# A change to a kernel

A Trainium2 kernel in raw Bass. Each change is traced through the code before it is run; then its result is given, and at the end why.

## The inputs

From the reference program:

~~~python
kernel_name = 'mk_conv_attn_hybrid_d2_conv_nchw128_340f67'
~~~

The reference program's inputs, by name, type and shape:

~~~text
x: float32 [8, 128, 64, 64]
L0_conv_W_in: float32 [128, 512]
L0_conv_conv_w: float32 [256, 2]
L0_conv_conv_b: float32 [256]
L0_conv_W_x: float32 [256, 40]
L0_conv_W_dt: float32 [8, 256]
L0_conv_b_dt: float32 [256]
L0_conv_A_log: float32 [256, 16]
L0_conv_D: float32 [256]
L0_conv_W_out: float32 [256, 128]
L0_conv_gn_gamma: float32 [128]
L0_conv_gn_beta: float32 [128]
L1_attn_W1: float32 [256, 16]
L1_attn_b1: float32 [16]
L1_attn_w2: float32 [16, 1]
L1_attn_b2: float32 [1]
L1_ffn_gate_w: float32 [64, 128]
L1_ffn_gate_b: float32 [64]
L1_ffn_weight1: float32 [64, 129, 512]
L1_ffn_weight2: float32 [64, 513, 128]
~~~

## The kernel

This version passes the check below. Parts that the changes do not touch are left out, as marked.

~~~python
from contextlib import ExitStack
import concourse.bass as bass
from concourse import mybir
ALU = mybir.AluOpType
ACT = mybir.ActivationFunctionType
AX = mybir.AxisListType
F32 = mybir.dt.float32
C = 128
L = 4096
DI = 256
NS = 16
T = 1024
NCH = L // T
SUP = 2048
NA = 16
NE = 64
# ... lines 17 to 20 left out
NDX = 6
NG32 = DI // 8
# ... lines 23 to 27 left out
class Sem:
    def __init__(self, handle):
        self.h, self.n, self.at = handle, 0, {}
    def tick(self, key, step=1):
        self.n += step
        assert self.at.setdefault(key, self.n) == self.n, key
        return step
class Waits:
    def __init__(self, e):
        self.e, self.passed = e, {}
    def wait_ge(self, sem, key):
        value = sem.at[key] if key in sem.at or self.e is not COUNTING else 1
        if self.passed.get(sem, 0) < value:
            self.e.wait_ge(sem.h, value)
            self.passed[sem] = value
# ... lines 43 to 47 left out
    tensor_reduce = bn_stats = bn_aggr = reciprocal = max = match_replace = memset = affine_select = op
COUNTING = Counting()
# ... lines 50 to 56 stand in the diff
            ("SP", "xl xo go bo xr do eo B C rt rx v0 mvo nl to xs fs fl xn el t1o xto lgo gl Gx bias W")):
        for _op in _ops.split():
            ENGINE[_op] = _engine
    TOOK = {"x2": 0.7, "z2": 0.62, "d3": 1.1, "l1": 4.7, "q": 1.16, "t2a": 0.65, "G1a": 3.8, "avv": 0.72, "dnv": 0.75,
# ... lines 61 to 63 left out
            "e3v": 1.65, "e4a": 0.72, "e4v": 0.77, "G0": 4.6, "G1": 2.5, "G1b": 4.4, "G1c": 4.4, "G1d": 4.7,
            "G3v": 0.72, "G4": 0.5, "x1": 2.1, "z1": 1.05, "d1": 2.1, "d2": 1.05, "y": 2.1, "mo": 2.1, "g2": 0.3,
# ... lines 66 to 71 stand in the diff
    RANK = {"S": 0, "ex": 0, "F": 0, "avv": 0, "dnv": 0, "q": 1, "av": 1, "dn": 1, "y": 2, "T": 5, "T4": 5,
            "rt": 0, "rx": 0, "B": 0, "C": 0, "e0": 1, "e0v": 1, "e1": 1, "e1v": 1, "x3": 2, "z3": 2, "d1v": 2,
            "d2v": 2, "d2n": 2, "d4": 2, "k1": 2}
    LAND, STORE, LOAD, SEM = 9.5, 3.0, 4.0, 0.15
    def __init__(self, NB):
        self.NB = NB
        self.order, self.bank, self.uses = [], {}, [0] * 8
        self.misc, self.closer, self.sums = [5, 6, 7], {}, 0
        self.slot, self.slot_before, self.users, self.ring = {}, {}, [None] * NTH, 0
        self.half, self.half_before = [None, None], {}
        self.ex_before, self.ex_user = {}, [None, None]
        self.e_before, self.last_e = {}, [None, None, None]
        self.xn_use, self.xn_last = {}, []
        self.needs, self.ends, self.clock = {}, {}, dict.fromkeys(("ACT", "DVE", "PE", "SP"), 0.0)
        self.bank4 = None
        names = ["T", "F", "S", "ex", "av", "avv", "convl", "x1", "conv", "gate", "low", "soft", "out", "rt", "rx", "BC", "q",
                 "scan", "y", "v", "vl", "norm", "nl", "pro0", "pro1", "fl", "xn", "el", "ea", "eb", "side", "gl", "Gx", "W"]
        self.streams = {n: [] for n in names}
        for b in range(NB):
            for g in range(NCH):
                self.project(b, g)
            self.scan(b)
            self.norm(b)
        for b in range(NB):
            for I in (1, 0):
                self.attention(b, I)
                self.epilogue(b, I)
        for a in range(NB // 2):
            self.gate(a)
        self.add("W", "bias", after=[("e1v", NB - 1, 0, 3)])
        for gi in range(NW):
            self.add("W", "W", gi, after=[("Gx", NB // 2 - 1, 0), ("dn", NB - 1, 0, 7)])
        self.run()
        self.tail()
    def add(self, stream, op, *k, after=()):
        st = (op, *k)
        assert st not in self.needs, st
        self.needs[st] = [x if isinstance(x[1], (int, float)) and isinstance(x[0], tuple) else (x, self.SEM)
# ... lines 110 to 115 stand in the diff
        add, last = self.add, 2 * g + 1
        n = NCH * NG32
        gone, normed = [], b - 2 if b >= 2 and g == 0 else 0 if b == 1 and g == 1 else -1
        if normed >= 0:
            gone = [(op, normed, kk) for kk in T0_ORDER[6:] for op in ("p4g", "p4f")] + [
# ... lines 121 to 126 left out
        for s in (2 * g, 2 * g + 1):
# ... lines 128 to 149 left out
            add("low", "d1v", b, s, after=[("d1", b, s)] + (
                [("d2", *prev, 1), (("bo", *prev), self.STORE)] if has else []))
            two = (b, s - 2) if s > 1 else (b - 1, s + 6)
# ... lines 153 to 163 stand in the diff
        add("soft", "k1", b, last, after=[("l1", b, g)])
        add("soft", "do", b, last, after=[("k1", b, last)])
        add("soft", "eo", b, last, after=[("k1", b, last)])
# ... lines 167 to 174 left out
        add, n = self.add, NCH * NG32
# ... lines 176 to 216 left out
        add, NB = self.add, self.NB
# ... lines 218 to 251 left out
        add = self.add
# ... lines 253 to 281 left out
        add, m2 = self.add, jb % 2
# ... lines 283 to 292 left out
        pair, before = jb // 2, (b - 1, 0) if I else (b, 1)
# ... lines 294 to 307 left out
        add, n = self.add, 8 * (I + 1) - 1
# ... lines 309 to 331 left out
        add = lambda *x, **k: self.add("side", *x, **k)
# ... lines 333 to 350 left out
        self.bank[key] = (i, self.uses[i])
        self.uses[i] += 1
    def bank_for(self, st):
# ... lines 354 to 357 left out
        found = [self.emptied(i) for i in self.misc]
        found = [f for f in found if f]
        return min(found, key=lambda f: f[1]) if found else None
    def emptied(self, i):
# ... lines 362 to 365 left out
    def run(self):
        heads = {n: 0 for n in self.streams}
        left = sum(len(x) for x in self.streams.values())
        while left:
            found = {}
            for name, todo in self.streams.items():
                if heads[name] == len(todo):
                    continue
                st = todo[heads[name]]
                at = 0.0
                for dep, late in self.needs[st]:
                    if dep not in self.ends:
                        break
                    at = max(at, self.ends[dep] + late)
                else:
                    if st[0] in self.EMPTIES or st[0] == "y":
                        bank = self.bank_for(st)
# ... lines 383 to 389 stand in the diff
            engine = min(start, key=lambda e: start[e])
            able = [f for f in found[engine] if f[0] <= start[engine] + 0.01]
            _, _, name, st = min(able, key=lambda f: (f[1], f[0]))
# ... lines 393 to 396 left out
    def put(self, st, start):
# ... lines 398 to 401 left out
        if op in self.EMPTIES:
            i, _ = self.bank_for(st)
# ... lines 404 to 414 left out
    def took(self, op, *k):
        if op in ("T", "T4", "F", "S", "ex"):
            _, I, jb = k[:3]
            w = SUP - max(0, jb * 128 - I * SUP)
            return {"T": 0.19 + 0.000833 * w, "T4": 0.2 + 0.00333 * w, "F": 0.84 + 0.0021 * w, "S": 0.1 + 0.00205 * w,
                    "ex": 0.22 + 0.000833 * w}[op]
# ... lines 421 to 426 stand in the diff
    def slots(self, key, w):
        if w > 1024:
# ... lines 429 to 440 left out
    def tail(self):
        NB = self.NB
# ... lines 443 to 467 left out
def hybrid_kernel(nc, NB, x, W_in, conv_w, conv_b, W_x, W_dt, b_dt, A_log, D, W_out, gn_gamma, gn_beta,
                  W1, b1, w2, b2, gate_w, gate_b, we1, we2, out):
    ctx = ExitStack()
    with ctx:
        def sb(name, shape, dt=F32):
            return ctx.enter_context(nc.sbuf_tensor(name, shape, dt))
        TR = ctx.enter_context(nc.psum_tensor("banks", [128, 8, 512], F32))
        def dram(name, shape):
            return nc.dram_tensor(name, shape, F32, kind="Internal").ap()
# ... lines 477 to 484 left out
        ident = sb("ident", [128, 128])
# ... lines 486 to 489 left out
        Wx = sb("Wx", [128, 2, 40])
        Wdt = sb("Wdt", [128, DI])
        Wo = sb("Wo", [128, 4, C])
        sel = sb("sel", [128, 4, 32])
        W1f = sb("W1f", [128, 8, NA])
        W1g = sb("W1g", [128, 8, NA])
        w2b = sb("w2b", [128, 4, 32])
        gw = sb("gw", [128, NE])
        gmask = sb("gmask", [128, 4])
        rmask = sb("rmask", [128, 8])
        cb = sb("cb", [128, 2])
        cbh = sb("cbh", [128, 2])
        bdt = sb("bdt", [128, 2])
        Dv = sb("Dv", [128, 4])
        An = sb("An", [128, NG32])
        gam = sb("gam", [128, 2])
        b1r = sb("b1r", [128, 1])
        w2r = sb("w2r", [128, 1])
# ... lines 508 to 513 stand in the diff
            a = top[0]
            top[0] += n
            assert top[0] <= ARENA, top[0]
# ... lines 517 to 520 left out
        DXR = [cut(T) for _ in range(NDX)]
# ... lines 522 to 526 left out
        BC = cut(512)
        shared = top[0]
        TZ, XC = halves(cut(T)), halves(cut(T))
        EV, MV2 = cut(2 * T), cut(2 * T)
        E8, MB = ([halves(v[:, T * e:T * e + T]) for e in range(2)] for v in (EV, MV2))
# ... lines 532 to 538 left out
        TH = [cut(SUP) for _ in range(NTH)]
# ... lines 540 to 544 left out
        EPa = [cut(512) for _ in range(2)]
        EPb, EPd = cut(512), cut(512)
        ST = cut(NG32)
# ... lines 548 to 556 left out
        wxl = TH[3][:, 0:2 * 40].rearrange("p (k n) -> p k n", k=2)
        w1l = TH[4][:, 0:2 * NA].rearrange("p (k n) -> p k n", k=2)
        al = TH[5][:, 0:NG32]
# ... lines 560 to 566 left out
        PT = arena[:, 18432:18432 + NE * NB].rearrange("p (e b) -> p e b", b=NB)
# ... lines 568 to 580 left out
        plan = Plan(NB)
        ORDER, BANK = plan.order, plan.bank
        def S(name):
# ... lines 584 to 591 stand in the diff
            S(n) for n in ("pad_ve", "x_in", "xc_out", "gt_out", "bc_out", "xr_in"))
        dt_out, dx_out, b_in, mo_out, mo_in, t0x_in, t0_out, xn_out, f_out, xn_in, t0l_in, t1_out = (
            several(n) for n in ("dt_out", "dx_out", "b_in", "mo_out", "mo_in", "t0x_in", "t0_out", "xn_out", "f_out",
                                 "xn_in", "t0l_in", "t1_out"))
        dt_in, dx_in, f_in = several("dt_in", NDT), several("dx_in", NDX), several("f_in", 8)
        c_in, yg_in, x2_out, lg_out = (S(n) for n in ("c_in", "yg_in", "x2_out", "lg_out"))
        tanh, score, exped, masked, filled_th = (S(n) for n in ("tanh", "score", "exped", "masked", "th_filled"))
        xth, zth, soft_ac, ln_ac, decay, t0_ac = (S(n) for n in ("xth", "zth", "soft_ac", "ln_ac", "decay", "t0_ac"))
        tx_ve, soft_ve, dt_ve, u_ve, scan_ve, st_ve, cu_ve, gate_ve, mo_ve, gn_ve, t0_ve, f_ve = (
            S(n) for n in ("tx_ve", "soft_ve", "dt_ve", "u_ve", "scan_ve", "st_ve", "cu_ve", "gate_ve", "mo_ve",
                           "gn_ve", "t0_ve", "f_ve"))
        gn_po, ln_po, y_mm, t0_mm, t1_mm = (S(n) for n in ("gn_po", "ln_po", "y_mm", "t0_mm", "t1_mm"))
        bn_ve, g_ve, rd_ve, t1_ve = (S(n) for n in ("bn_ve", "g_ve", "rd_ve", "t1_ve"))
        lgl_in, xt_in, top_ve, gexp_ac = (
            S("lgl_in"), [S("xt_in0"), S("xt_in1")], S("top_ve"), S("gexp_ac"))
        bias_in, w_in, gelu_ac, oe_ve = (
            S("bias_in"), [S(f"w_in{i}") for i in range(NW)], S("gelu_ac"), S("oe_ve"))
# ... lines 609 to 627 left out
        def group(w):
            u, gg = w // 8, PERM[w % 8]
            return w // NG32, 8 * (u % 4) + gg, gg
        def dt_slot(b, w):
            return (b * NCH * NG32 + w) % NDT
        def dx_slot(b, w):
            return (b * NCH * NG32 + w) % NDX
# ... lines 635 to 645 left out
        def written(q_, *key):
            i, u = BANK[key]
            q_.wait_ge(filled[i], u + 1)
        def evacuated(q_, *key):
            i, u = BANK[key]
            q_.wait_ge(emptied[i], u + 1)
        def piece_before(b, t, back):
            return (b, t - back) if t >= back else (b - 1, t - back + 8)
        def shared_left(q_, b):
            if b + 1 < NB:
                s = 2 * plan.early(b + 1) - 1
                for x in (s - 1, s):
                    q_.wait_ge(dt_out[x % 2], (b + 1, x))
                    q_.wait_ge(dx_out[x % 2], (b + 1, x))
# ... lines 660 to 668 left out
        def tensor(e):
            q_ = Waits(e)
            def opened(key):
                i, u = BANK[key]
# ... lines 673 to 683 stand in the diff
                    t = e.transpose(TR[:, i, 128 * j:128 * j + 128], src[j], ident[:, :])
                t.then_inc(f.h, f.tick(u))
            for op, *k in ORDER:
# ... lines 687 to 695 left out
                elif op == "z1":
                    b, t, h = k
                    i, f, u = opened((op, *k))
# ... lines 699 to 704 stand in the diff
                    e.matmul(TR[0:40, i, :], Wx[:, 0, :], XC[:, 0, :], start=True, stop=False)
                    e.matmul(TR[0:40, i, :], Wx[:, 1, :], XC[:, 1, :], start=False, stop=True).then_inc(f.h, f.tick(u))
                elif op == "d2":
                    b, t, h = k
                    evacuated(q_, "d1", b, t)
                    i, f, u = opened((op, *k))
                    e.matmul(TR[:, i, :], Wdt[32:40, h * 128:h * 128 + 128], BC[32:40, :], start=True,
# ... lines 712 to 717 stand in the diff
                        for w in (2 * p, 2 * p + 1):
                            _, _, gg = group(w)
# ... lines 720 to 863 left out
                elif op in ("H", "O"):
# ... lines 865 to 881 left out
                    if go >= 0:
# ... lines 883 to 894 left out
                        e.transpose(TR[:, i, 0:128], OR, ident[:, :]).then_inc(f.h, f.tick(u))
# ... lines 896 to 901 left out
                elif op == "oe":
# ... lines 903 to 905 left out
                    e.transpose(TR[:, i, 0:128], acc[:, 2 * a * NE:2 * a * NE + 2 * NE],
                                ident[:, :]).then_inc(f.h, f.tick(u))
                elif op == "fo":
# ... lines 909 to 911 left out
                    for c in range(8):
                        i, f, u = opened(("fo", b, c))
                        e.matmul(TR[:, i, :], OE[lo:lo + NE, 128 * (b // 2):128 * (b // 2) + 128],
                                 MTs[b // 2][lo:lo + NE, chunk(c)], start=True, stop=True).then_inc(f.h, f.tick(u))
        def vector(e):
            q_ = Waits(e)
            def full(key):
# ... lines 919 to 952 stand in the diff
                    v = e.bn_stats(B4[n][:, j, :], TR[:, i, 128 * j:128 * j + 128])
                v.then_inc(bn_ve.h, bn_ve.tick((*key, "s")))
# ... lines 955 to 958 left out
            def normed(key, n, dst):
# ... lines 960 to 964 left out
                v.then_inc(emptied[i].h, emptied[i].tick(u + 1))
            for op, *k in ORDER:
                if op == "x0":
                    b = k[0]
                    if b:
                        written(q_, "z1", b - 1, 7, 1)
                    e.memset(XS[:, 0:1], 0.0).then_inc(pad_ve.h, pad_ve.tick(b))
# ... lines 972 to 980 stand in the diff
                elif op == "z3":
                    b, t, h = k
                    i, f, u = full(("z1", *k))
# ... lines 984 to 989 stand in the diff
                    if t or b:
                        q_.wait_ge(bc_out, piece_before(b, t, 1))
                    e.tensor_copy(BC[0:40, :], TR[0:40, i, :]).then_inc(f.h, f.tick(u))
                elif op == "d2v":
                    b, t, h = k
                    i, f, u = full(("d2", *k))
                    if t > 1 or b:
                        q_.wait_ge(dt_out[t % 2], piece_before(b, t, 2))
# ... lines 998 to 1001 left out
                elif op == "d2n":
                    b, t = k
                    s = t % 2
                    if t > 1 or b:
                        q_.wait_ge(dx_out[s], piece_before(b, t, 2))
                    for h in range(2):
                        evacuated(q_, "d2", *k, h)
                    e.tensor_scalar(MB[s], E8[s], 0.0, None, ALU.max).then_inc(soft_ve.h, soft_ve.tick((*k, "max")))
                    q_.wait_ge(soft_ve, (*k, "max"))
                    e.scalar_tensor_tensor(out=E8[s], in0=MB[s], scalar=-2.0, in1=E8[s], op0=ALU.mult,
                                           op1=ALU.add).then_inc(soft_ve.h, soft_ve.tick((*k, "neg")))
# ... lines 1013 to 1023 stand in the diff
                elif op == "k1":
                    b, t = k
                    s = t % 2
                    q_.wait_ge(ln_ac, (b, t // 2))
                    e.tensor_tensor(E8[s], E8[s], MB[s], ALU.add).then_inc(dt_ve.h, dt_ve.tick((*k, "dt")))
# ... lines 1029 to 1031 left out
                    e.tensor_tensor(MB[s], XC if s else TZ, E8[s], ALU.mult).then_inc(dt_ve.h, dt_ve.tick(tuple(k)))
                elif op == "u":
                    b, w = k
                    c, _, _ = group(w)
# ... lines 1036 to 1038 left out
                    e.tensor_tensor(DXR[x], DXR[x], BR[c % 2], ALU.mult).then_inc(u_ve.h, u_ve.tick(tuple(k)))
                elif op == "h":
                    b, w = k
                    c, g, _ = group(w)
                    x = dx_slot(b, w)
                    q_.wait_ge(u_ve, tuple(k))
                    q_.wait_ge(decay, tuple(k))
                    if c:
                        q_.wait_ge(st_ve, (b, w - NG32))
                    e.tensor_tensor_scan(DXR[x], DTR[dt_slot(b, w)], DXR[x], ST[:, g:g + 1] if c else 0.0,
                                         ALU.mult, ALU.add).then_inc(scan_ve.h, scan_ve.tick(tuple(k)))
                elif op == "k":
                    b, w = k
                    _, g, _ = group(w)
                    q_.wait_ge(scan_ve, tuple(k))
                    e.tensor_copy(ST[:, g:g + 1], DXR[dx_slot(b, w)][:, T - 1:T]).then_inc(st_ve.h,
                                                                                         st_ve.tick(tuple(k)))
                elif op == "c":
                    b, w = k
                    c, _, _ = group(w)
                    x = dx_slot(b, w)
                    q_.wait_ge(scan_ve, tuple(k))
                    if c < NCH - 1:
                        q_.wait_ge(st_ve, tuple(k))
                    q_.wait_ge(c_in, (b, c))
                    e.tensor_tensor(DXR[x], DXR[x], CR, ALU.mult).then_inc(cu_ve.h, cu_ve.tick(tuple(k)))
                elif op == "v1":
                    b, n = k
                    i, f, u = full(("y", *k))
                    kb = n % 4
                    q_.wait_ge(yg_in, (*k, "gate"))
                    e.scalar_tensor_tensor(out=YZ[kb], in0=YZ[kb], scalar=Dv[:, kb:kb + 1], in1=TR[:, i, :],
                                           op0=ALU.mult, op1=ALU.add).then_inc(f.h, f.tick(u))
                    q_.wait_ge(f, u)
                    e.tensor_tensor(YZ[kb], YZ[kb], GT, ALU.mult).then_inc(gate_ve.h, gate_ve.tick(tuple(k)))
# ... lines 1074 to 1335 left out
                elif op == "fo":
# ... lines 1337 to 1339 left out
                    for c in range(8):
                        i, f, u = full(("fo", b, c))
                        e.tensor_tensor(t_[:, chunk(c)], t_[:, chunk(c)], TR[:, i, :],
# ... lines 1343 to 1351 stand in the diff
                    if t % 2 == 0 and h == 0:
                        norm_left(q_, b, t // 2)
                    if t or b:
                        before = piece_before(b, t, 1)
                        written(q_, "d1", *before)
                        q_.wait_ge(xc_out, before)
# ... lines 1358 to 1365 stand in the diff
                        q_.wait_ge(soft_ve, (b, t - 1))
                    elif t or b:
                        q_.wait_ge(dt_ve, piece_before(b, t, 2))
                    written(q_, "z1", *k)
                    e.activation(TZ[:, h, :], TR[:, BANK[("z1", *k)][0], :], ACT.Tanh,
# ... lines 1371 to 1378 stand in the diff
                    e.activation(EV, EV, ACT.Ln, bias=1.0).then_inc(ln_ac.h, ln_ac.tick((b, g)))
                elif op == "q":
# ... lines 1381 to 1386 stand in the diff
                elif op == "t2a":
                    b, n = k
# ... lines 1389 to 1392 left out
                    e.activation(TT[s], M[s], ACT.Tanh, scale=0.5).then_inc(t0_ac.h, t0_ac.tick((b, n)))
                elif op == "T":
# ... lines 1395 to 1404 left out
                    e.activation(TH[plan.slot[key][q]][:, lo:SUP], Fq[:, I * SUP + lo:I * SUP + SUP], ACT.Tanh,
                                 bias=gcol(b, jb, 4 * q + m)).then_inc(tanh.h, tanh.tick(tuple(k)))
                elif op == "T4":
                    b, I, jb, m = k
                    cs, _ = cols(b, I, jb)
# ... lines 1410 to 1412 left out
                    e.activation(t4[:, :, 0:w], t4[:, :, 0:w], ACT.Tanh).then_inc(tanh.h, tanh.tick((*k, 0)))
                elif op == "ex":
# ... lines 1415 to 1421 left out
                    e.activation(EX[jb % 2][:, cs:SUP], S4[:, cs - sh:SUP - sh], ACT.Exp,
                                 bias=b2r[:, 0:1]).then_inc(exped.h, exped.tick(tuple(k)))
                elif op == "G1a":
                    a = k[0]
                    q_.wait_ge(top_ve, (a, "neg"))
                    e.activation(MTs[a], LG, ACT.Exp, bias=T8[:, 9:10],
                                 accum_out=T8[:, 10:11]).then_inc(gexp_ac.h, gexp_ac.tick(a))
                elif op == "H":
                    gi = k[0]
                    i, u = BANK[("ht", gi)]
                    q_.wait_ge(emptied[i], u + 1)
# ... lines 1433 to 1436 left out
        def gpsimd(e):
            q_ = Waits(e)
            def step(ins, name):
                ins.then_inc(po_const.h, po_const.tick(name))
                q_.wait_ge(po_const, name)
            step(e.memset(ident[:, :], 0.0), 0)
            step(e.affine_select(out=ident[:, :], in_=ident[:, :], compare_op=ALU.not_equal, fill=1.0, base=0,
                                 pattern=[[-1, 128]], channel_multiplier=1), 1)
            e.memset(gmask[:], 1.0 / 32)
# ... lines 1446 to 1451 stand in the diff
            step(e.affine_select(out=gmask[:, :], in_=gmask[:, :], compare_op=ALU.is_ge, fill=0.0, base=31,
                                 pattern=[[32, 4]], channel_multiplier=-1), 8)
# ... lines 1454 to 1459 left out
            for op, *k in ORDER:
# ... lines 1461 to 1472 left out
                elif op == "ex":
                    b, I, jb = k
                    cs, diag = cols(b, I, jb)
                    if diag:
                        q_.wait_ge(exped, tuple(k))
                        e.affine_select(out=EX[jb % 2][:, cs:cs + 128], in_=EX[jb % 2][:, cs:cs + 128],
                                        compare_op=ALU.is_gt, fill=0.0, base=0, pattern=[[1, 128]],
# ... lines 1480 to 1490 stand in the diff
                (gam[:, 0:1], gn_gamma.rearrange("(p a) -> p a", a=1)),
# ... lines 1492 to 1504 stand in the diff
                    if t or b:
                        written(q_, "z1", *piece_before(b, t, 1), 1)
# ... lines 1507 to 1512 stand in the diff
                    e.dma_start(rows3(xcd[k[0]], k[1]), XC).then_inc(xc_out.h, xc_out.tick(tuple(k), 16))
                elif op == "go":
                    for h in range(2):
                        evacuated(q_, "z1", *k, h)
                    e.dma_start(rows3(gtd[k[0]], k[1]), TZ).then_inc(gt_out.h, gt_out.tick(tuple(k), 16))
                elif op == "bo":
                    evacuated(q_, "d1", *k)
                    e.dma_start(bcd[k[0]][:, chunk(k[1])], BC[0:2 * NS, :]).then_inc(bc_out.h,
                                                                                   bc_out.tick(tuple(k), 16))
                elif op == "xr":
                    b, g = k
                    q_.wait_ge(xc_out, (b, 2 * g))
                    q_.wait_ge(soft_ve, (b, 2 * g + 1))
                    e.dma_start(TZ, rows3(xcd[b], 2 * g)).then_inc(xr_in.h, xr_in.tick((b, g), 16))
                elif op == "do":
                    b, t = k
                    q_.wait_ge(dt_ve, (b, t, "dt"))
                    e.dma_start(rows3(dtd[b], t), E8[t % 2]).then_inc(dt_out[t % 2].h,
                                                                     dt_out[t % 2].tick((b, t), 16))
                elif op == "eo":
                    b, t = k
                    q_.wait_ge(dt_ve, (b, t))
                    e.dma_start(rows3(dxd[b], t), MB[t % 2]).then_inc(dx_out[t % 2].h,
                                                                     dx_out[t % 2].tick((b, t), 16))
                elif op == "B":
                    b, c = k
                    q_.wait_ge(bc_out, (b, 2 * c + 1))
# ... lines 1540 to 1735 left out
        ctx.enter_context(nc.allow_non_contiguous_dma(reason="small constants, strided rows"))
# ... lines 1737 to 1746 left out
def kernel(**inputs):
# ... lines 1748 to 1753 left out
    for name in _INS:
        a = _np.ascontiguousarray(inputs[name])
        arrays[f"in_{name}_dram"] = a
        args.append(nc.dram_tensor(f"in_{name}_dram", a.shape, _mybir.dt.from_np(a.dtype), kind="ExternalInput").ap())
# ... lines 1758 to 1762 left out
~~~

## The check

Each version is built for the chip and then run in the instruction-level simulator with its race detector on. The run must end, and the outputs must be finite and agree with the reference within bounds. A version can fail by a data race, a semaphore race, a deadlock, NaN or inf, wrong values, a read of memory that it has not written, or a refusal by the build. The simulator fills memory that was never written with NaN and refuses most reads of bytes that still belong to an earlier tile. The race detector takes semaphore waits and drains, with what follows from them, as order. Queue order serves between TensorE's matmuls and transposes, except in the row-tile case below; on another engine it does not order a compute instruction's write after an earlier compute instruction's read, whatever the distance. It also counts as data races, when nothing orders them, two engines on one PSUM bank and 32-partition quadrant, reads included; two matmuls from different row tiles of one tiling mode into one bank and quadrant; and two Pool instructions in which different Q7 cores both read or both write the same 16 partitions, the cores being counted from each operand's start partition. A wait on an engine's compute instruction covers its earlier compute instructions. Most reads of SBUF or PSUM bytes last written under another tensor's name are refused, padding included.

## Change 1, to the kernel above

~~~diff
--- before.py
+++ after.py
@@ -50,7 +50,7 @@
 class Plan:
     ENGINE = {}
     for _engine, _ops in (
-            ("ACT", "T T4 ex x2 z2 d3 l1 q t2a G1a"),
+            ("ACT", "T T4 ex x2 z2 d3 d4a l1 q t2a G1a"),
             ("DVE", "F avv dnv x0 x3 z3 d1v d2v d2n d4 k1 u h c k v1 mov g1 g2v t1 t2 p1v p2v p3v p4g p4f e0v "
                     "e1v e2v e3v e4a e4v G0 G1 G1b G1c G1d G3v G4"),
             ("PE", "S av dn x1 z1 d1 d2 y mo g2 p1 p2 p3g p3f e0 e1 e2 e3 e4 G2 G3"),
@@ -66,6 +66,7 @@
             "p1": 1.1, "p2": 1.1, "p3g": 1.05, "p3f": 1.05, "e0": 2.5, "e1": 1.1, "e2": 1.1, "e3": 1.1, "e4": 1.05,
             "G2": 1.1, "G3": 2.5, "dn": 2.3, "v0": 2.4, "nl": 1.2, "Gx": 1.2, "bias": 1.2, "W": 1.2}
     ISSUE = 0.6
+    LIGHT = {"x2": 1.4, "x3": 0.75, "d1v": 0.65, "d2v": 1.3, "d4a": 2.3, "d4": 2.2, "k": 0.25}
     EMPTIES = {"x1": "x3", "z1": "z3", "d1": "d1v", "d2": "d2v", "mo": "mov", "g2": "g2v", "p1": "p2v", "p2": "p3v",
                "p3g": "p4g", "p3f": "p4f", "e0": "e0v", "e1": "e1v", "e2": "e3v", "e3": "e4a", "e4": "e4v",
                "G2": "G3v", "G3": "G4"}
@@ -110,6 +111,13 @@
                           for x in after]
         self.streams[stream].append(st)
         return st
+    def light(self, b, s):
+        return b == 0 or b == 1 and s < 2 * self.early(1)
+    def engine(self, st):
+        op, k = st[0], st[1:]
+        if op in ("d1v", "d2v") and self.light(*k[:2]) or op == "k" and k[0] == 0:
+            return "ACT"
+        return self.ENGINE[op]
     def early(self, b):
         return 0 if b == 0 else 1 if b == 1 else NCH
     def project(self, b, g):
@@ -153,11 +161,16 @@
             for h in range(2):
                 add("low", "d2", b, s, h, after=[("d1v", b, s)])
                 add("low", "d2v", b, s, h, after=[("d2", b, s, h)] + (
-                    [(("do", *two), self.STORE)] if two[0] >= 0 else []) + (gone if s % 2 == 0 else []))
-            add("low", "d2n", b, s, after=[("d2v", b, s, 1)] + (
-                [(("eo", *two), self.STORE)] if two[0] >= 0 else []))
-            add("low", "d3", b, s, after=[("d2n", b, s)])
-            add("low", "d4", b, s, after=[("d3", b, s), (("go", b, s), self.STORE)])
+                    [((op, *two), self.STORE) for op in ("do", "eo")] if two[0] >= 0 else []) + (gone if s % 2 == 0 else []))
+            if self.light(b, s):
+                add("low", "d3", b, s, after=[("d2v", b, s, 1)])
+                add("low", "d4a", b, s, after=[("d3", b, s), (("go", b, s), self.STORE)])
+                add("low", "d4", b, s, after=[("d4a", b, s)])
+            else:
+                add("low", "d2n", b, s, after=[("d2v", b, s, 1)] + (
+                    [(("eo", *two), self.STORE)] if two[0] >= 0 else []))
+                add("low", "d3", b, s, after=[("d2n", b, s)])
+                add("low", "d4", b, s, after=[("d3", b, s), (("go", b, s), self.STORE)])
             add("out", "bo", b, s, after=[("d1v", b, s)])
         add("soft", "xr", b, g, after=[("d4", b, last), (("xo", b, last - 1), self.STORE)])
         add("soft", "l1", b, g, after=[("d4", b, last)])
@@ -383,7 +396,7 @@
                         if bank is None:
                             continue
                         at = max(at, bank[1])
-                    found.setdefault(self.ENGINE[st[0]], []).append((at, self.RANK.get(st[0], 3), name, st))
+                    found.setdefault(self.engine(st), []).append((at, self.RANK.get(st[0], 3), name, st))
             assert found, [(todo[heads[n]], [d for d, _ in self.needs[todo[heads[n]]] if d not in self.ends])
                            for n, todo in self.streams.items() if heads[n] < len(todo)]
             start = {e: max(self.clock[e], min(f[0] for f in c)) for e, c in found.items()}
@@ -421,6 +434,8 @@
         if op == "av":
             lo = max(0, 256 * k[2] - k[1] * SUP)
             return 2.1 if lo <= 512 * k[3] else 1.2
+        if op in self.LIGHT and (k[0] == 0 if op == "k" else self.light(*k[:2])):
+            return self.LIGHT[op]
         return self.TOOK.get(op, self.ISSUE)
     def shifted(self, jb, cs):
         return SUP - cs <= 1024 and jb % 2 == 0
@@ -508,6 +523,7 @@
         b2r = sb("b2r", [128, 1])
         gb = sb("gb", [128, 1])
         mhalf = sb("mhalf", [128, 4])
+        neg1 = sb("neg1", [128, 1])
         arena = sb("arena", [128, ARENA])
         top = [0]
         def cut(n):
@@ -584,8 +600,8 @@
             return Sem(ctx.enter_context(nc.semaphore(name)))
         filled = [S(f"bank{i}_filled") for i in range(8)]
         emptied = [S(f"bank{i}_emptied") for i in range(8)]
-        const_in, po_const, ve_const, ac_const, pe_const = (
-            S(n) for n in ("const_in", "po_const", "ve_const", "ac_const", "pe_const"))
+        const_in, early_in, po_const, ve_const, ac_const, pe_const = (
+            S(n) for n in ("const_in", "early_in", "po_const", "ve_const", "ac_const", "pe_const"))
         def several(name, n=2):
             return [S(f"{name}{i}") for i in range(n)]
         pad_ve, x_in, xc_out, gt_out, bc_out, xr_in = (
@@ -673,11 +689,7 @@
                 if u:
                     q_.wait_ge(emptied[i], u)
                 return i, filled[i], u + 1
-            q_.wait_ge(const_in, "all")
-            q_.wait_ge(po_const, "all")
             q_.wait_ge(ve_const, "early")
-            e.transpose(TR[:, 7, 0:NE], EPa[0][0:NE, 0:C], ident[0:NE, 0:NE]).then_inc(pe_const.h, pe_const.tick("gw"))
-            q_.wait_ge(ve_const, "all")
             def turn4(key, src):
                 i, f, u = opened(key)
                 for j in range(4):
@@ -699,6 +711,11 @@
                     e.matmul(TR[:, i, :], WinS[:, h * 128:h * 128 + 128], XS[:, 1:513], start=True,
                              stop=True).then_inc(f.h, f.tick(u))
                 elif op == "d1":
+                    if k == [0, 1]:
+                        q_.wait_ge(const_in, "all")
+                        q_.wait_ge(po_const, "all")
+                        e.transpose(TR[:, 4, 0:NE], EPa[0][0:NE, 0:C], ident[0:NE, 0:NE]).then_inc(
+                            pe_const.h, pe_const.tick("gw"))
                     i, f, u = opened((op, *k))
                     for h in range(2):
                         evacuated(q_, "x1", *k, h)
@@ -712,6 +729,7 @@
                              stop=True).then_inc(f.h, f.tick(u))
                 elif op == "y":
                     b, p = k
+                    q_.wait_ge(ve_const, "all")
                     i, f, u = opened(("y", b, p // 4)) if p % 4 == 0 else (5, filled[5], BANK[("y", b, p // 4)][1] + 1)
                     q_.wait_ge(cu_ve, (b, 2 * p + 1))
                     for half in range(2):
@@ -919,34 +937,36 @@
                 i, u = BANK[key]
                 q_.wait_ge(filled[i], u + 1)
                 return i, emptied[i], u + 1
-            q_.wait_ge(const_in, "all")
+            for j in range(4):
+                e.memset(TR[:, 2 * j:2 * j + 2, :], 0.0)
+            q_.wait_ge(early_in, "all")
             e.tensor_copy(WinS[:, :], wil[:, DI:2 * DI])
             cw2 = cwrow.rearrange("p (d k) -> p k d", k=2)
             for j in range(2):
                 e.tensor_tensor(Wc[:, j, :], wil[:, 0:DI], cw2[:, j, :], ALU.mult)
+            e.tensor_scalar(cbh[:, :], cb[:, :], 0.5, None, ALU.mult)
             e.tensor_scalar(Wx[:, :, 0:16], wxl[:, :, 8:24], 0.25, None, ALU.mult)
             e.tensor_scalar(Wx[:, :, 16:32], wxl[:, :, 24:40], 0.5, None, ALU.mult)
-            e.tensor_scalar(Wx[:, :, 32:40], wxl[:, :, 0:8], 0.5, None, ALU.mult)
-            e.tensor_scalar(Dv[:, :], Dv[:, :], 0.5, None, ALU.mult)
-            e.tensor_scalar(Wo[:, :, :], Wo[:, :, :], 0.5, None, ALU.mult)
-            e.memset(sel[:, :, :], 0.0).then_inc(ve_const.h, ve_const.tick("sel"))
-            e.tensor_scalar(cbh[:, :], cb[:, :], 0.5, None, ALU.mult)
-            e.tensor_copy(W1f[:, :, :], w1l[:, 0:1, :].to_broadcast([128, 8, NA]))
-            e.memset(w2b[:, :, :], 0.0).then_inc(ve_const.h, ve_const.tick("w2b"))
-            e.tensor_copy(W1g[:, :, :], w1l[:, 1:2, :].to_broadcast([128, 8, NA]))
-            q_.wait_ge(po_const, "all")
-            q_.wait_ge(ve_const, "w2b")
-            for m in range(4):
-                e.tensor_reduce(sel[:, m, 8 * m:8 * m + 8], ident[:, :].rearrange("p (n c) -> p c n", c=8), AX.X,
-                                ALU.add)
-                e.tensor_scalar(w2b[:, m, 8 * m:8 * m + 8], rmask[:, :], w2r[:, 0:1], None, ALU.mult)
-            for j in range(4):
-                z = e.memset(TR[:, 2 * j:2 * j + 2, :], 0.0)
-            z.then_inc(ve_const.h, ve_const.tick("early"))
-            q_.wait_ge(ac_const, "al")
-            e.tensor_scalar(An[:, :], al, -1.0, None, ALU.mult)
-            q_.wait_ge(pe_const, "gw")
-            e.tensor_copy(gw[:, :], TR[:, 7, 0:NE]).then_inc(ve_const.h, ve_const.tick("all"))
+            e.tensor_scalar(Wx[:, :, 32:40], wxl[:, :, 0:8], 0.5, None, ALU.mult).then_inc(ve_const.h,
+                                                                                          ve_const.tick("early"))
+            def later_constants():
+                q_.wait_ge(const_in, "all")
+                q_.wait_ge(po_const, "all")
+                e.tensor_scalar(Dv[:, :], Dv[:, :], 0.5, None, ALU.mult)
+                e.tensor_scalar(Wo[:, :, :], Wo[:, :, :], 0.5, None, ALU.mult)
+                e.memset(sel[:, :, :], 0.0)
+                e.tensor_copy(W1f[:, :, :], w1l[:, 0:1, :].to_broadcast([128, 8, NA]))
+                e.memset(w2b[:, :, :], 0.0).then_inc(ve_const.h, ve_const.tick("w2b"))
+                e.tensor_copy(W1g[:, :, :], w1l[:, 1:2, :].to_broadcast([128, 8, NA]))
+                q_.wait_ge(ve_const, "w2b")
+                for m in range(4):
+                    e.tensor_reduce(sel[:, m, 8 * m:8 * m + 8], ident[:, :].rearrange("p (n c) -> p c n", c=8), AX.X,
+                                    ALU.add)
+                    e.tensor_scalar(w2b[:, m, 8 * m:8 * m + 8], rmask[:, :], w2r[:, 0:1], None, ALU.mult)
+                q_.wait_ge(ac_const, "al")
+                e.tensor_scalar(An[:, :], al, -1.0, None, ALU.mult)
+                q_.wait_ge(pe_const, "gw")
+                e.tensor_copy(gw[:, :], TR[:, 4, 0:NE]).then_inc(ve_const.h, ve_const.tick("all"))
             def stats(key, n):
                 i, f, u = full(key)
                 for j in range(4):
@@ -972,9 +992,10 @@
                 elif op == "x3":
                     b, t, h = k
                     q_.wait_ge(xth, tuple(k))
-                    e.tensor_scalar(XC[:, h, :], XC[:, h, :], 1.0, None, ALU.add).then_inc(tx_ve.h,
-                                                                                          tx_ve.tick(tuple(k)))
-                    q_.wait_ge(tx_ve, tuple(k))
+                    if not plan.light(b, t):
+                        e.tensor_scalar(XC[:, h, :], XC[:, h, :], 1.0, None, ALU.add).then_inc(tx_ve.h,
+                                                                                              tx_ve.tick(tuple(k)))
+                        q_.wait_ge(tx_ve, tuple(k))
                     i, f, u = full(("x1", *k))
                     e.scalar_tensor_tensor(out=XC[:, h, :], in0=TR[:, i, :], scalar=cb[:, h:h + 1], in1=XC[:, h, :],
                                            op0=ALU.add, op1=ALU.mult).then_inc(f.h, f.tick(u))
@@ -984,6 +1005,8 @@
                     q_.wait_ge(zth, tuple(k))
                     e.scalar_tensor_tensor(out=TZ[:, h, :], in0=TZ[:, h, :], scalar=1.0, in1=TR[:, i, :],
                                            op0=ALU.add, op1=ALU.mult).then_inc(f.h, f.tick(u))
+                elif op in ("d1v", "d2v", "k") and plan.engine((op, *k)) == "ACT":
+                    pass
                 elif op == "d1v":
                     b, t = k
                     i, f, u = full(("d1", *k))
@@ -1013,11 +1036,16 @@
                 elif op == "d4":
                     b, t = k
                     s = t % 2
+                    if k == [0, 1]:
+                        later_constants()
                     q_.wait_ge(soft_ac, tuple(k))
-                    q_.wait_ge(gt_out, tuple(k))
-                    e.tensor_scalar(TZ, E8[s], 1.0, -1.0, ALU.add, ALU.add).then_inc(soft_ve.h,
-                                                                                    soft_ve.tick((*k, "one")))
-                    q_.wait_ge(soft_ve, (*k, "one"))
+                    if plan.light(b, t):
+                        q_.wait_ge(soft_ac, (*k, "one"))
+                    else:
+                        q_.wait_ge(gt_out, tuple(k))
+                        e.tensor_scalar(TZ, E8[s], 1.0, -1.0, ALU.add, ALU.add).then_inc(soft_ve.h,
+                                                                                        soft_ve.tick((*k, "one")))
+                        q_.wait_ge(soft_ve, (*k, "one"))
                     e.tensor_tensor(TZ, E8[s], TZ, ALU.subtract).then_inc(soft_ve.h, soft_ve.tick((*k, "rest")))
                     q_.wait_ge(soft_ve, (*k, "rest"))
                     e.tensor_tensor(MB[s], MB[s], TZ, ALU.add).then_inc(soft_ve.h, soft_ve.tick(tuple(k)))
@@ -1343,9 +1371,6 @@
                                         ALU.add).then_inc(f.h, f.tick(u))
         def scalar(e):
             q_ = Waits(e)
-            q_.wait_ge(const_in, "all")
-            e.activation(al, al, ACT.Exp).then_inc(ac_const.h, ac_const.tick("al"))
-            q_.wait_ge(ve_const, "all")
             for op, *k in ORDER:
                 if op == "x2":
                     b, t, h = k
@@ -1358,8 +1383,45 @@
                         if t % 2 == 0:
                             q_.wait_ge(dt_ve, before)
                     written(q_, "x1", *k)
+                    light = plan.light(b, t)
                     e.activation(XC[:, h, :], TR[:, BANK[("x1", *k)][0], :], ACT.Tanh, bias=cbh[:, h:h + 1],
-                                 scale=0.5).then_inc(xth.h, xth.tick(tuple(k)))
+                                 scale=0.5).then_inc(xth.h, xth.tick((*k, "tanh") if light else tuple(k)))
+                    if light:
+                        q_.wait_ge(xth, (*k, "tanh"))
+                        e.activation(XC[:, h, :], XC[:, h, :], ACT.Identity, bias=1.0).then_inc(xth.h,
+                                                                                               xth.tick(tuple(k)))
+                elif op == "d1v" and plan.light(*k):
+                    b, t = k
+                    written(q_, "d1", *k)
+                    if t or b:
+                        q_.wait_ge(bc_out, piece_before(b, t, 1))
+                    i, u = BANK[("d1", *k)]
+                    e.activation(BC[0:40, :], TR[0:40, i, :], ACT.Identity).then_inc(emptied[i].h,
+                                                                                   emptied[i].tick(u + 1))
+                elif op == "d2v" and plan.light(*k[:2]):
+                    b, t, h = k
+                    s = t % 2
+                    written(q_, "d2", *k)
+                    if t > 1 or b:
+                        q_.wait_ge(dt_out[s], piece_before(b, t, 2))
+                        q_.wait_ge(dx_out[s], piece_before(b, t, 2))
+                    i, u = BANK[("d2", *k)]
+                    e.activation(MB[s][:, h, :], TR[:, i, :], ACT.Relu, bias=bdt[:, h:h + 1])
+                    e.activation(E8[s][:, h, :], TR[:, i, :], ACT.Abs, bias=bdt[:, h:h + 1]).then_inc(
+                        emptied[i].h, emptied[i].tick(u + 1))
+                elif op == "d4a":
+                    b, t = k
+                    q_.wait_ge(soft_ac, tuple(k))
+                    q_.wait_ge(gt_out, tuple(k))
+                    e.activation(TZ, E8[t % 2], ACT.Identity, bias=1.0).then_inc(soft_ac.h, soft_ac.tick((*k, "add")))
+                    q_.wait_ge(soft_ac, (*k, "add"))
+                    e.activation(TZ, TZ, ACT.Identity, bias=neg1[:, 0:1]).then_inc(soft_ac.h, soft_ac.tick((*k, "one")))
+                elif op == "k" and k[0] == 0:
+                    b, w = k
+                    _, g, _ = group(w)
+                    q_.wait_ge(scan_ve, tuple(k))
+                    e.activation(ST[:, g:g + 1], DXR[dx_slot(b, w)][:, T - 1:T], ACT.Identity).then_inc(
+                        st_ve.h, st_ve.tick(tuple(k)))
                 elif op == "z2":
                     b, t, h = k
                     if t % 2:
@@ -1371,8 +1433,17 @@
                                  scale=0.5).then_inc(zth.h, zth.tick(tuple(k)))
                 elif op == "d3":
                     b, t = k
-                    q_.wait_ge(soft_ve, (*k, "neg"))
-                    e.activation(E8[t % 2], E8[t % 2], ACT.Exp).then_inc(soft_ac.h, soft_ac.tick(tuple(k)))
+                    light = plan.light(b, t)
+                    if k == [0, 0]:
+                        q_.wait_ge(const_in, "all")
+                        e.activation(al, al, ACT.Exp).then_inc(ac_const.h, ac_const.tick("al"))
+                    if light:
+                        for h in range(2):
+                            evacuated(q_, "d2", *k, h)
+                    else:
+                        q_.wait_ge(soft_ve, (*k, "neg"))
+                    e.activation(E8[t % 2], E8[t % 2], ACT.Exp, scale=-1.0 if light else 1.0).then_inc(
+                        soft_ac.h, soft_ac.tick(tuple(k)))
                 elif op == "l1":
                     b, g = k
                     q_.wait_ge(soft_ve, (b, 2 * g + 1))
@@ -1381,6 +1452,7 @@
                     b, w = k
                     _, g, _ = group(w)
                     s = dt_slot(b, w)
+                    q_.wait_ge(ve_const, "all")
                     q_.wait_ge(dt_in[s], (b, w))
                     e.activation(DTR[s], DTR[s], ACT.Exp,
                                  scale=An[:, g:g + 1]).then_inc(decay.h, decay.tick(tuple(k)))
@@ -1446,6 +1518,7 @@
             e.memset(rmask[:], 1.0)
             e.memset(ones[:], 1.0)
             e.memset(pick[:], 1.0)
+            e.memset(neg1[:], -1.0)
             step(e.memset(mhalf[:], -0.5), 6)
             step(e.affine_select(out=gmask[:, :], in_=gmask[:, :], compare_op=ALU.is_ge, fill=0.0, base=0,
                                  pattern=[[-32, 4]], channel_multiplier=1), 7)
@@ -1480,11 +1553,12 @@
                                         channel_multiplier=-1).then_inc(masked.h, masked.tick(tuple(k)))
         def sync(e):
             q_ = Waits(e)
-            loads = [
+            early = [
                 (wil, W_in), (cwrow, conv_w.rearrange("d k -> (d k)").partition_broadcast(128)),
                 (cb[:, :], conv_b.rearrange("(h p) -> p h", p=128)),
                 (wxl, W_x.rearrange("(k p) n -> p k n", p=128)), (Wdt[32:40, :], W_dt),
-                (bdt[:, :], b_dt.rearrange("(h p) -> p h", p=128)),
+                (bdt[:, :], b_dt.rearrange("(h p) -> p h", p=128))]
+            loads = [
                 (Dv[0:64, :], D.rearrange("(k p) -> p k", p=64)), (Dv[64:128, :], D.rearrange("(k p) -> p k", p=64)),
                 (Wo[0:64, :, :], W_out.rearrange("(k p) n -> p k n", p=64)),
                 (Wo[64:128, :, :], W_out.rearrange("(k p) n -> p k n", p=64)),
@@ -1492,13 +1566,13 @@
                 (gam[:, 1:2], gn_beta.rearrange("(p a) -> p a", a=1)),
                 (w1l, W1.rearrange("(k p) n -> p k n", p=128)), (b2r[:, :], b2.partition_broadcast(128)),
                 (EPa[0][0:NE, 0:C], gate_w), (gb[0:NE, :], gate_b.rearrange("(p a) -> p a", a=1)),
-                (gb[NE:2 * NE, :], gate_b.rearrange("(p a) -> p a", a=1))]
-            loads.append((b1r[:, :], b1.rearrange("(p a) -> p a", a=1).unsqueeze(0).to_broadcast([8, NA, 1])))
-            loads.append((w2r[:, :], w2.unsqueeze(0).to_broadcast([8, NA, 1])))
+                (gb[NE:2 * NE, :], gate_b.rearrange("(p a) -> p a", a=1)),
+                (b1r[:, :], b1.rearrange("(p a) -> p a", a=1).unsqueeze(0).to_broadcast([8, NA, 1])),
+                (w2r[:, :], w2.unsqueeze(0).to_broadcast([8, NA, 1]))]
             for n in range(NS):
                 loads.append((al[8 * n:8 * n + 8, :], A_log.rearrange("(g c) n -> n c g", c=8)[n]))
-            for n, (dst, src) in enumerate(loads):
-                e.dma_start(dst, src).then_inc(const_in.h, const_in.tick("all" if n == len(loads) - 1 else n, 16))
+            for n, (dst, src) in enumerate(early):
+                e.dma_start(dst, src).then_inc(early_in.h, early_in.tick("all" if n == len(early) - 1 else n, 16))
             for op, *k in ORDER:
                 if op == "xl":
                     b, t = k
@@ -1507,6 +1581,10 @@
                     d = (e.dma_start(XS[:, 0:513], xd[b][:, 512 * t - 1:512 * t + 512]) if t
                          else e.dma_start(XS[:, 1:513], xd[b][:, 0:512]))
                     d.then_inc(x_in.h, x_in.tick((b, t), 16))
+                    if k == [0, 0]:
+                        for n, (dst, src) in enumerate(loads):
+                            e.dma_start(dst, src).then_inc(const_in.h,
+                                                           const_in.tick("all" if n == len(loads) - 1 else n, 16))
                 elif op == "xo":
                     for h in range(2):
                         evacuated(q_, "x1", *k, h)
~~~

### Trace

1. Hunks in order.
- ENGINE gains `d4a` on ACT, and LIGHT adds timings.
- `light` and `engine` move `d1v`, `d2v` (b=0, and b=1 with s<2) and `k` (b=0) to ACT.
- `project` drops `d2n` and adds `d4a` for light pieces. `run` and `took` follow this.
- A new SBUF tile `neg1` [128,1] and a new semaphore `early_in` appear.
- PE drops its opening waits on `const_in`, `po_const` and `ve_const` "all". The gate transpose moves to `d1` (0,1) and from bank 7 to bank 4. `y` waits "all".
- DVE: the PSUM memsets come first, `early_in` feeds the first constants, and `later_constants` runs at `d4` (0,1).
- DVE `x3` and `d4` are shortened, and DVE skips ops that ACT now holds.
- ACT drops its opening waits and gains the new ops. `d3` takes over the `al` exponent and `q` waits "all".
- Pool memsets `neg1`. SP splits its loads into `early` before the loop and `loads` after `xl` (0,0).

2. `light` with numbers: `early(1)` is 1, so pieces (0,0..7), (1,0) and (1,1) are light. Piece (1,2) is the first on the old path. The plan's `needs` have no `d2n` for light pieces, and `d3` depends on `("d2v", b, s, 1)`, which exists.

3. Can the start lock up? SP issues six early loads and then `xl` (0,0), whose printed wait is skipped for t=0, b=0. DVE waits `early_in`, then ticks "early" (value 1). PE passes "early". ACT `d3` (0,0) waits `const_in`, which SP issues right after `xl` (0,0). PE `d1` (0,1) waits `const_in` and `po_const`, then ticks "gw". DVE at `d4` (0,1) waits `ac_const` from `d3` (0,0) and `pe_const` from `d1` (0,1), both earlier in stream "low". `y` and `q` wait "all" (value 3), which needs only those. No cycle appears.

4. Early constants: does `d2` (0,0) read `Wdt[32:40]` in order? PE waited "early", and DVE had waited `early_in` "all" before that tick. The ACT bias tiles `cbh` and `bdt` are reached through `written(q_, "x1", ...)` and `written(q_, "d2", ...)`, hence through PE and "early". The PSUM memsets precede the "early" instruction on DVE, so they are covered too.

5. Later constants: `sel` loses its tick, but the "w2b" tick comes after `e.memset(sel...)`, so the wait on "w2b" covers both memsets before the `tensor_reduce` writes. `ident` and `rmask` follow `po_const` "all". `Wo` and `gw` reach PE through the wait in `y`, and `An` reaches ACT through the one in `q`; `Dv` is read by DVE in `v1`, behind `full(("y", ...))`, a fill that PE makes after its wait in `y`. Whether an omitted Pool line waits for "sel" cannot be seen. Likewise, whether any early projection uses bank 4 lies in the omitted body of `bank_for`; the printed default list is `[5, 6, 7]`.

6. ACT `d1v`: `BC` is rewritten for piece t while `d2` (t-1) may still be reading it? ACT waits filled for `d1` t, and PE issued `d2` (t-1) before it in stream "low", so that wait covers the reads. The store is covered by `bc_out`. At (1,2) DVE takes over. Its `full(("d1", ...))` follows PE's `evacuated` wait on (1,1), so ACT's write is ordered.

7. ACT `d2v`: `MB[s]` and `E8[s]` were read by `eo` and `do` two pieces earlier. Both `dt_out[s]` and `dx_out[s]` are waited. The tick sits on the Abs instruction, and `d3` waits both halves' `emptied`, so Relu and Abs are both complete. Does `emptied[i]` now have two incrementers that could mix? Use u+1 is filled only after PE waits `emptied` at u, so the increments are chained.

8. Arithmetic: `exp(-|x|)` through `scale=-1.0`, with `MB` = relu(x). `d4a` forms (E+1) and then adds -1, and `d4` subtracts that from E. These are the same values as before. The two `d4a` instructions are joined by `soft_ac` "add", and DVE waits "one".

9. ACT `k` for b=0: `scan_ve` is waited, and DVE's `c` and `h` wait `st_ve`. The DVE increments for b=1 come after DVE has waited on b=0's values through those. The `x3` path waits the second `xth` tick, which follows the in-place Identity.

10. The new tile `neg1`. Pool writes it with `e.memset(neg1[:], -1.0)`, and the following `step(...)` ticks `po_const` (key 6). ACT reads it in `e.activation(TZ, TZ, ACT.Identity, bias=neg1[:, 0:1])`. First reader: `d4a` (0,0). Who orders this read after the memset? The waits in `d4a` are `soft_ac` (0,0), `gt_out` (0,0) and `soft_ac` "add"; none is on `po_const`.

11. Following each source back for an indirect path:
- `soft_ac` is ACT's own.
- `gt_out` comes from SP's `go`, which waits `emptied` of `z1`, from DVE `z3`.
- DVE has so far waited `early_in`, ACT's ticks and PE fills. Its first `po_const` wait is inside `later_constants`, at `d4` (0,1).
- PE's first `po_const` wait is at `d1` (0,1). Stream "low" places that after `d4` (0,0), hence after `d4a` (0,0).
- `const_in`, waited by `d3` (0,0), counts SP loads. SP waits nothing from Pool in the printed lines before them.
- The ACT lines for `x2`, `z2`, `d1v` and `d2v` wait only on PE fills, stores, `xth`, and DVE sums for later pieces.

The removed `q_.wait_ge(ve_const, "all")` at ACT's start was a link that reached Pool, because DVE had waited `po_const` "all" before it. Nothing replaces it ahead of (0,0). The Trainium skill's overview says engines run in parallel and synchronize only through semaphores, so Pool's write and ACT's read are unordered.

12. Would it show as a read of unwritten bytes first? Pool's memset of one column stands near the start of its program, a few instructions in. ACT gets to `d4a` (0,0) after loads, matmuls, a store and several activations, many microseconds later. The bytes are therefore in place in simulated time, and the missing order is what is reported.

13. Weighing: the race on `neg1` between Pool's memset and ACT's `d4a` (0,0) holds on every schedule, since no printed wait joins the two. The hidden points (bank 4, "sel") are only possible faults. The forecast is a data race on `neg1` reported by the detector, with the values otherwise right.

Verdict before the run: it fails with a data race (chance of passing: 6 in 100).

### Result

The version deadlocked.

~~~text
DeadlockException: Deadlock detected!
simulate(): machine quiescent with 22 timeline(s) still parked — deadlock:
  core 0 I-33454: parked on SemWait { wait: SyncWait { sync_type: semaphore, id: 179, ant_name: Some("xth"), wait_mode: sem_ge_imm, wait_value: Some(6), wait_reg: None }, receive_overhead_ns: 11 }
  core 0 I-54222: parked on SemWait { wait: SyncWait { sync_type: semaphore, id: 107, ant_name: Some("bank7_filled"), wait_mode: sem_ge_imm, wait_value: Some(2), wait_reg: None }, receive_overhead_ns: 8 }
  core 0 I-64829: parked on SemWait { wait: SyncWait { sync_type: semaphore, id: 194, ant_name: Some("gn_ve"), wait_mode: sem_ge_imm, wait_value: Some(6), wait_reg: None }, receive_overhead_ns: 35 }
[cut]
~~~

## Trying a fix

The printed part of the message, which is cut, shows a wait for `xth` 6, the second tick of `x2` (0,1,0), and one for `bank7_filled` 2. PE's own wait is not visible. `Sem.tick` numbers keys in the order in which whole engine programs are walked. Change 1 made ACT tick `emptied[i]` beside DVE, and `st_ve` for batch 0. With DVE likely walked first, DVE's late keys take the low numbers and ACT's early keys the high ones, so PE waits on `emptied` for a count that cannot arrive. A repair must count each engine separately and send each wait to the engine that ticks its key; doing this in `wait_ge` also serves left-out waits. Steps 10 and 11 rightly found `neg1` unordered; a wait on `po_const` key 6 closes that.

~~~diff
--- before.py
+++ after.py
@@ -29,4 +29,5 @@
     def __init__(self, handle):
         self.h, self.n, self.at = handle, 0, {}
+        self.other = None
     def tick(self, key, step=1):
         self.n += step
@@ -37,4 +38,6 @@
         self.e, self.passed = e, {}
     def wait_ge(self, sem, key):
+        if key not in sem.at and sem.other is not None:
+            sem = sem.other
         value = sem.at[key] if key in sem.at or self.e is not COUNTING else 1
         if self.passed.get(sem, 0) < value:
@@ -601,4 +604,7 @@
         filled = [S(f"bank{i}_filled") for i in range(8)]
         emptied = [S(f"bank{i}_emptied") for i in range(8)]
+        emptied_ac = [S(f"bank{i}_emptied_ac") for i in range(8)]
+        for i in range(8):
+            emptied[i].other = emptied_ac[i]
         const_in, early_in, po_const, ve_const, ac_const, pe_const = (
             S(n) for n in ("const_in", "early_in", "po_const", "ve_const", "ac_const", "pe_const"))
@@ -617,4 +623,6 @@
             S(n) for n in ("tx_ve", "soft_ve", "dt_ve", "u_ve", "scan_ve", "st_ve", "cu_ve", "gate_ve", "mo_ve",
                            "gn_ve", "t0_ve", "f_ve"))
+        st_ac = S("st_ac")
+        st_ve.other = st_ac
         gn_po, ln_po, y_mm, t0_mm, t1_mm = (S(n) for n in ("gn_po", "ln_po", "y_mm", "t0_mm", "t1_mm"))
         bn_ve, g_ve, rd_ve, t1_ve = (S(n) for n in ("bn_ve", "g_ve", "rd_ve", "t1_ve"))
@@ -1397,6 +1405,6 @@
                         q_.wait_ge(bc_out, piece_before(b, t, 1))
                     i, u = BANK[("d1", *k)]
-                    e.activation(BC[0:40, :], TR[0:40, i, :], ACT.Identity).then_inc(emptied[i].h,
-                                                                                   emptied[i].tick(u + 1))
+                    e.activation(BC[0:40, :], TR[0:40, i, :], ACT.Identity).then_inc(emptied_ac[i].h,
+                                                                                   emptied_ac[i].tick(u + 1))
                 elif op == "d2v" and plan.light(*k[:2]):
                     b, t, h = k
@@ -1409,7 +1417,8 @@
                     e.activation(MB[s][:, h, :], TR[:, i, :], ACT.Relu, bias=bdt[:, h:h + 1])
                     e.activation(E8[s][:, h, :], TR[:, i, :], ACT.Abs, bias=bdt[:, h:h + 1]).then_inc(
-                        emptied[i].h, emptied[i].tick(u + 1))
+                        emptied_ac[i].h, emptied_ac[i].tick(u + 1))
                 elif op == "d4a":
                     b, t = k
+                    q_.wait_ge(po_const, 6)
                     q_.wait_ge(soft_ac, tuple(k))
                     q_.wait_ge(gt_out, tuple(k))
@@ -1422,5 +1431,5 @@
                     q_.wait_ge(scan_ve, tuple(k))
                     e.activation(ST[:, g:g + 1], DXR[dx_slot(b, w)][:, T - 1:T], ACT.Identity).then_inc(
-                        st_ve.h, st_ve.tick(tuple(k)))
+                        st_ac.h, st_ac.tick(tuple(k)))
                 elif op == "z2":
                     b, t, h = k
~~~

Every semaphore touched is now ticked by one engine, so its numbers follow that engine's program, and each wait finds the semaphore that holds its key. `neg1` gains an order through `po_const`. Nine more semaphores must fit, and the left-out reset between the counting walk and the real one must reach them. A hidden use of bank 4 or of the late constants' memory could still show a race. These risks weigh less than the evidence for the numbering fault. Chance of passing: 66 in 100.

The patched version was refused by the build.

~~~text
AssertionError: 2
  line 1847, in kernel: hybrid_kernel(nc, shape[0], *args, out)
  line 1827, in hybrid_kernel: block.scalar(scalar)
  line 1408, in scalar: emptied_ac[i].tick(u + 1))
  line 34, in tick: assert self.at.setdefault(key, self.n) == self.n, key
~~~

### A second try, on top of the first

The refusal says nothing against the first cause; that patch fell short, and the simulator was not reached. The assertion in `Sem.tick` fired for key 2 of `emptied_ac`, from `d1v` on ACT, inside `block.scalar(scalar)`. A program is walked once to record `at` and once to emit. Both walks need to start at `n` 0, for otherwise the second reaches a higher number than the recorded one. The left-out code that restores `n` likely names the older lists and so misses the new list. A repair can restart these counts before each walk. Only `scalar` ticks `emptied_ac` and `st_ac`, so setting their `n` to 0 at its start is exact for both walks and rests on no left-out line.

~~~diff
--- before.py
+++ after.py
@@ -1380,4 +1380,6 @@
         def scalar(e):
             q_ = Waits(e)
+            for own in (*emptied_ac, st_ac):
+                own.n = 0
             for op, *k in ORDER:
                 if op == "x2":
~~~

Both walks of `scalar` now give the same number to every key of the nine semaphores, so the assertion should hold and the waits of the other engines resolve to counts that ACT reaches. The start-up deadlock should then be gone. What the build error still hides is the simulator's view of the moved constants and of bank 4, where a race or a second lock-up could appear; that keeps the chance moderate. Chance of passing: 72 in 100.

The patched version passed the check.

The pass confirms per-engine counts and the lookup in `wait_ge`; the patched version was not run on a chip. The patch cures the fault and keeps the change's moves to ACT, at the price of nine semaphores. The first try said that a repair must count each engine separately; that was too strict, since for `emptied` a wait on the number of the bank use may serve as well where the increments are chained. Which engine is walked first is not printed, and the pass does not show it. How the left-out lines restore `n` was a guess; resetting at the start of `scalar` does not rest on it. The wait on `po_const` was not tested alone, so it is not proven that the check needed it.

## Why change 1 failed

A wait's number is a running count, by `self.n += step` and `value = sem.at[key]`, not the bank use. Before the change the printed releases of these banks, and all printed `st_ve` ticks, were DVE's, so count and program order agreed. A chip would hang too: the immediates sit in the program, and the Trainium skill's page on debugging hangs lists unsatisfiable semaphore waits as a cause.

The trace in hindsight. Step 7 asked the right question, whether two incrementers of `emptied[i]` could mix, and closed it with "Use u+1 is filled only after PE waits `emptied` at u". That orders the increments but assumes that the waited number is u. Step 9 made the same slip for `st_ve`. The `evacuated` wait on (1,1) in step 6 and the waits of `d3` in step 7 rest on the same numbers. Step 3 left `emptied` out of its search for a lock-up, so its "No cycle appears" did not show that the start can run.

Steps 10 and 11 found a missing order on `neg1` that the printed lines support, and the patched version adds `q_.wait_ge(po_const, 6)` in `d4a`; no run shows whether it would have been reported. Step 13 ranked it first and expected the values to be otherwise right. `d4a` needs `d3`, which already waits on `emptied` for both `d2` halves, so a wrong count there or earlier could stop ACT before it. Step 12 likewise took for granted that ACT gets to `d4a` (0,0).

To carry over. When a change moves some of a semaphore's increments to a second engine, check how the builder turns a wait's key into a number: a counter advanced engine by engine can give wrong values even where the increments themselves are ordered.
